# A change to a kernel

A Trainium2 kernel in raw Bass. Each change is traced through the code before it is run; then its result is given, and at the end why.

## The inputs

From the reference program:

~~~python
kernel_name = 'mk_gnn_ffn_d1_gnn_r8_2196e6'
~~~

The reference program's inputs, by name, type and shape:

~~~text
x: float32 [6250, 256]
src: int32 [100000]
dst: int32 [100000]
edge_weight: float32 [100000]
L0_gnn_W: float32 [256, 256]
L0_gnn_b: float32 [256]
L0_ffn_Wr: float32 [256, 8]
L0_ffn_br: float32 [8]
L0_ffn_W1: float32 [8, 256, 512]
L0_ffn_b1: float32 [8, 512]
L0_ffn_W2: float32 [8, 512, 256]
L0_ffn_b2: float32 [8, 256]
L0_ffn_gamma: float32 [256]
L0_ffn_beta: float32 [256]
~~~

## The kernel

This version passes the check below. Parts that the changes do not touch are left out, as marked.

~~~python
import concourse.bass as bass
from concourse import mybir
from contextlib import ExitStack
class Steps:
    def __init__(self, eng, sem):
        self.eng, self.sem, self.base, self.n = eng, sem, 0, 0
    def add(self, ins):
        ins.then_inc(self.sem, 1)
        self.n += 1
        return ins
    def wait(self, n=None):
        self.eng.wait_ge(self.sem, self.base + (self.n if n is None else n))
    def link(self, ins):
        self.add(ins)
        self.wait()
    def at(self, base):
        self.base, self.n = base, 0
def wait_from(eng, sem, value):
    if isinstance(value, int) and value <= 0:
        return
    eng.wait_ge(sem, value)
def gnn_ffn_kernel(nc, x_d, src_d, dst_d, ew_d, W_d, b_d, Wr_d, br_d, W1_d, b1_d, W2_d, b2_d, gamma_d, beta_d, out_d):
# ... lines 23 to 25 left out
    i32 = mybir.dt.int32
# ... lines 27 to 29 left out
    P = 128
    N, D = x_d.shape
    E = src_d.shape[0]
# ... lines 33 to 36 left out
    NT = -(-N // P)
    NFULL = N // P
    TAIL = N - NFULL * P
    G = 8
    Q = -(-E // (G * P))
    QFULL = E // (G * P)
    EREST = E - QFULL * G * P
    EPAD = G * P - EREST
    K = 4
    NB = Q * G // K
    DUMMY = NT * P
    ROWS = DUMMY + P
    PADSRC = DUMMY - 1
# ... lines 50 to 54 left out
    sums_d = [nc.dram_tensor(f"sums{k}_d", [ROWS, D], fp32, kind="Internal").ap() for k in range(K)]
    starts_d = nc.dram_tensor("starts_d", [Q, G // K], i32, kind="Internal").ap()
    with ExitStack() as ctx:
        def sb(name, shape, dt=fp32):
            return ctx.enter_context(nc.sbuf_tensor(name, shape, dt))
        def sem(name):
# ... lines 61 to 67 stand in the diff
        identb = sb("identb", [P, P], bf16)
        ones = sb("ones", [P, P])
        iota = sb("iota", [P, P])
        before = sb("before", [P, P])
        dummyc = sb("dummyc", [P, 1])
        W = sb("W", [P, DC, D])
        b_row = sb("b_row", [1, D])
# ... lines 75 to 78 left out
        dis = sb("dis", [P, NT])
# ... lines 80 to 89 left out
        rows_to = sb("rows_to", [P, S4, K], i32)
        rows_of = sb("rows_of", [P, S4, K], i32)
        nat = sb("nat", [P, 4, G // K])
        starts_i = sb("starts_i", [P, G // K], i32)
        far = sb("far", [P, 2])
        flag_i = sb("flag_i", [P, 1], i32)
# ... lines 96 to 99 left out
        pick_i = sb("pick_i", [1, TOP], i32)
        wtop = sb("wtop", [P, TOP])
        b1s = sb("b1s", [P, TOP, FC])
        with ExitStack() as early:
            arena = early.enter_context(nc.sbuf_tensor("arena", [P, 8192], fp32))
# ... lines 105 to 114 left out
        def part(t, at, shape, dt=fp32):
            n = 1
            for s in shape:
                n *= s
            if dt == bf16:
                n = (n + 1) // 2
            v = t[:, at:at + n]
            if dt != fp32:
                v = v.bitcast(dt)
            if len(shape) == 2:
                v = v.rearrange("p (a b) -> p a b", b=shape[1])
            if len(shape) == 3:
                v = v.rearrange("p (a b c) -> p a b c", b=shape[1], c=shape[2])
            return v
        scratch = hT[:, :, :].rearrange("p c n -> p (c n)")
        GP = G * P
        src_i = part(arena, 0, [GP], i32)
        dst_i = part(arena, GP, [GP], i32)
        w_n = part(arena, 2 * GP, [GP])
        src_n = part(arena, 3 * GP, [GP])
        dst_n = part(arena, 4 * GP, [GP])
# ... lines 136 to 160 stand in the diff
        placed = part(scratch, 6 * GP, [2, K, P])
        mixT = part(scratch, 7 * GP, [2, K, P])
# ... lines 163 to 169 stand in the diff
        y = part(flat, 2 * K * D, [K, D])
        b2s = part(flat, 2 * K * D, [TOP, D])
# ... lines 172 to 178 stand in the diff
        s_pad = sem("s_pad")
        s_src, s_dst, s_ew = sem("s_src"), sem("s_dst"), sem("s_ew")
        s_x0, s_x, s_W, s_wr, s_gb = sem("s_x0"), sem("s_x"), sem("s_W"), sem("s_wr"), sem("s_gb")
        s_const = sem("s_const")
        s_zero = sem("s_zero")
        s_cleared = sem("s_cleared")
        s_dve = sem("s_dve")
        s_var, s_root = sem("s_var"), sem("s_root")
        s_dis = sem("s_dis")
        s_nat = sem("s_nat")
        s_starts, s_starts_d, s_starts_r = sem("s_starts"), sem("s_starts_d"), sem("s_starts_r")
        s_far, s_farall, s_flag = sem("s_far"), sem("s_farall"), sem("s_flag")
        s_turn = sem("s_turn")
# ... lines 192 to 202 stand in the diff
        s_same = sem("s_same")
        s_placed = sem("s_placed")
        s_dup, s_sh, s_to = sem("s_dup"), sem("s_sh"), sem("s_to")
        s_own = sem("s_own")
        s_of = sem("s_of")
# ... lines 208 to 231 left out
        def tiles_of_x(eng, step, all_of_x=False):
            assert (NT - 5) % 4 == 0 and CT >= 5
# ... lines 234 to 239 left out
                    step(4 * i + 3 + m, (3 + m) % 4)
            for t in range(NT - 2, NT):
                step(t, t % 4)
        block = ctx.enter_context(nc.Block())
        x_v = x_d[0:NFULL * P, :].rearrange("(t p) d -> p t d", p=P)
# ... lines 245 to 257 stand in the diff
            sp.wait_ge(s_const, 1)
            sp.dma_start(x[0:TAIL, NFULL, :], x_d[NFULL * P:N, :]).then_inc(s_x, 16)
            sp.wait_ge(s_x, 16 * XCH)
            sp.wait_ge(s_zero, 1)
            for k in range(K):
                v = sums_d[k].rearrange("(p r) d -> p (r d)", p=P)
                n = ROWS * D // P // ZCH
                for c in range(ZCH):
                    sp.dma_start(v[:, c * n:(c + 1) * n], zeros).then_inc(s_cleared, 16)
            sp.wait_ge(s_starts, 1)
            sp.dma_start(starts_d, starts_i[0:Q, :]).then_inc(s_starts_d, 16)
# ... lines 269 to 279 left out
            def windows(i):
                _, starts_of = nc.values_load_multi_w_load_instructions(starts[0:1, bass.ds(i * S4, S4)],
                                                                        engines=(mybir.EngineType.SP,), min_val=0, max_val=N - P)
                for n, at in enumerate(starts_of):
                    wait_from(sp, s_msg, S4 * (i - 1) + n + 1)
                    sp.dma_start(window[:, n * K, :], table_d[bass.ds(at, P), :]).then_inc(s_window[n], 16)
            gathers = sp.value_load(flag_i[0:1, 0:1], min_val=0, max_val=1)
            with sp.If(gathers < 1):
                windows(0)
                with sp.Fori(1, NB // S4) as i:
                    windows(i)
            for k in range(K):
                sp.wait_ge(s_scat[k], 16 * NB)
            def read_back(p, slot, n=2):
                for k in range(K):
                    v = sums_d[k][bass.ds(p * (2 * P), n * P), :] if not isinstance(p, int) else sums_d[k][p * 2 * P:(p * 2 + n) * P, :]
# ... lines 296 to 307 left out
            for e, pick in enumerate(picks):
                sp.dma_start(W1raw[:, e * DC:(e + 1) * DC, :], W1_d[bass.ds(pick, 1), :, :].rearrange("o (c p) f -> p (o c) f", p=P)).then_inc(s_w1[e], 16)
            for e, pick in enumerate(picks):
                sp.dma_start(W2raw[:, e * FC:(e + 1) * FC, :], W2_d[bass.ds(pick, 1), :, :].rearrange("o (c p) n -> p (o c) n", p=P)).then_inc(s_w2[e], 16)
                with nc.allow_non_contiguous_dma(reason="a column of 512 biases"):
                    sp.dma_start(b1s[:, e, :], b1_d[bass.ds(pick, 1), :].rearrange("o (c p) -> p (o c)", p=P)).then_inc(s_b12, 16)
                sp.dma_start(b2s[:, e, :], b2_d[bass.ds(pick, 1), :].broadcast_to([P, D])).then_inc(s_b12, 16)
            with sp.Fori(0, NFULL // K) as i:
                sp.wait_ge(s_y, K * i + K)
                sp.dma_start(out_d[bass.ds(i * (K * P), K * P), :].rearrange("(t p) d -> p t d", p=P), y).then_inc(s_out, 16)
            sp.wait_ge(s_last, 4)
            sp.dma_start(out_d[NFULL * P:N, :], z[0:TAIL, 0, :]).then_inc(s_out, 16)
# ... lines 320 to 327 stand in the diff
            nc.gpsimd.memset(colsum[:, :, NT:NT + 1], 0.0)
            nc.gpsimd.iota(dummyc[:, :], [[0, 1]], base=DUMMY, channel_multiplier=1,
                           allow_small_or_imprecise_dtypes=True).then_inc(s_const, 1)
            nc.gpsimd.memset(eps[:, :], EPS)
            nc.gpsimd.memset(ones[:, :], 1.0).then_inc(s_const, 1)
            nc.gpsimd.memset(half_power[:, :], -0.5).then_inc(s_const, 1)
            nc.gpsimd.memset(ident[:, :], 0.0).then_inc(s_const, 1)
            pool.wait_ge(s_const, 6)
            nc.gpsimd.affine_select(out=ident[:, :], in_=ident[:, :], compare_op=ALU.not_equal, fill=1.0, base=0,
                                    pattern=[[-1, P]], channel_multiplier=1).then_inc(s_const, 1)
            nc.gpsimd.affine_select(out=before[:, :], in_=ones[:, :], compare_op=ALU.is_gt, fill=0.0, base=0,
                                    pattern=[[-1, P]], channel_multiplier=1).then_inc(s_const, 1)
# ... lines 340 to 350 stand in the diff
                nc.gpsimd.tensor_tensor(rstd[:, n:n + m, :], var[:, n:n + m, :],
                                        half_power[:, 0:m].unsqueeze(2), ALU.pow).then_inc(s_root, 1)
            def pool_root(t, m):
                pool.wait_ge(s_var, t + 1)
                wait_from(pool, s_ln, t - 3)
                root(m)
# ... lines 357 to 369 stand in the diff
                v = dis[:, c * CT:(c + 1) * CT]
                nc.gpsimd.tensor_tensor(v, v, half_power[:, 0:CT], ALU.pow).then_inc(s_dis, 1)
            pool.wait_ge(s_cleared, 16 * ZCH * K)
            pool.wait_ge(s_flag, 1)
            def scatter(b, n):
                pool.wait_ge(s_sums, b + 1)
                pool.wait_ge(s_to, b + 1)
                for j in range(K):
                    wait_from(pool, s_scat[j], 16 * b)
                    if not isinstance(b, int):
                        pool.sem_inc(s_go, 1)
                    pool.indirect_dma_start(
                        out=sums_d[j], out_offset=bass.IndirectOffsetOnAxis(ap=rows_to[:, n, j:j + 1], axis=0),
                        in_=sums[:, n * K + j, :], in_offset=None, compute_op=ALU.add).then_inc(s_scat[j], 16)
            def gather(b, n):
                pool.wait_ge(s_of, b + 1)
                wait_from(pool, s_msg, b - S4 + 1)
                if not isinstance(b, int):
                    pool.sem_inc(s_go, 1)
                for j in range(K):
                    pool.indirect_dma_start(
                        out=window[:, n * K + j, :], out_offset=None, in_=table_d,
                        in_offset=bass.IndirectOffsetOnAxis(ap=rows_of[:, n, j:j + 1], axis=0)).then_inc(s_window[n], 16)
            gathers = pool.value_load(flag_i[0:1, 0:1], min_val=0, max_val=1)
            with pool.If(gathers < 1):
                for n in range(S4):
                    scatter(n, n)
                with pool.Fori(1, NB // S4) as i:
                    for n in range(S4):
                        scatter(S4 * i + n, n)
            with pool.Else():
# ... lines 401 to 404 left out
                with pool.Fori(1, NB // S4) as i:
# ... lines 406 to 409 left out
            def pair(slot, turn, n=2):
                pool.wait_ge(s_back[slot], 16 * K * turn)
                a = back[:, slot * K:slot * K + 2, 0:n * D]
                nc.gpsimd.tensor_tensor(a, a, back[:, slot * K + 2:slot * K + 4, 0:n * D], ALU.add).then_inc(s_pair, 1)
# ... lines 414 to 417 left out
            assert NP % SL == 0
# ... lines 419 to 434 left out
            def residual(t, j):
                pool.wait_ge(s_res, t + 1)
                nc.gpsimd.tensor_tensor(z[:, j, :], z[:, j, :], b2c[:, :], ALU.add).then_inc(s_hb, 1)
            def scaled(t, j, i):
                tt = slice(t, t + 1) if isinstance(t, int) else bass.ds(t, 1)
                pool.wait_ge(s_zn, t + 1)
                nc.gpsimd.tensor_tensor(zg[:, j, :], z[:, j, :], gamma[:, :], ALU.mult).then_inc(s_zg, 1)
                pool.wait_ge(s_zg, t + 1)
                pool.sem_inc(s_go, 1)
                nc.gpsimd.tensor_tensor(zg[:, j:j + 1, :], zg[:, j:j + 1, :], x[:, tt, :], ALU.add).then_inc(s_zx, 1)
                pool.wait_ge(s_zx, t + 1)
                wait_from(pool, s_out, 16 * i)
                nc.gpsimd.tensor_tensor(y[:, j, :], zg[:, j, :], beta[:, :], ALU.add).then_inc(s_y, 1)
# ... lines 448 to 453 left out
                    scaled(K * i + j, j, i)
            pool_group(0, K)
            with pool.Fori(1, NFULL // K) as i:
                pool_group(i, K)
            pool.wait_ge(s_var, NT + NP + 1 + NFULL // K + 1)
# ... lines 459 to 485 stand in the diff
            act.dma_start(beta[:, :], beta_d.rearrange("(o n) -> o n", o=1).broadcast_to([P, D])).then_inc(s_gb, 16)
            def xs(t):
                return x[:, slice(t, t + 1) if isinstance(t, int) else bass.ds(t, 1), :]
            def row_sum(t, m):
                nc.scalar.activation(unread.unsqueeze(1), xs(t), ACT.Copy, accum_out=stats[:, m, 0:1]).then_inc(s_mom, 1)
# ... lines 491 to 493 left out
            def row_squares(t, m):
                act.wait_ge(s_mom, 3 * t + 2)
                act.sem_inc(s_tock, 1)
                nc.scalar.activation(unread.unsqueeze(1), xs(t), ACT.Square, bias=mv[:, m, 0:1],
# ... lines 498 to 504 left out
            def support_out(t):
                tt = slice(t, t + 1) if isinstance(t, int) else bass.ds(t, 1)
                act.wait_ge(s_sup, t + 1)
                nc.scalar.copy(h[:, tt, :], bank[2][:, None, 0:D]).then_inc(s_supout, 1)
            def act_rows(t, m):
                ahead = not isinstance(t, int) or t + 2 < NT
# ... lines 511 to 514 left out
                nc.scalar.activation(ln.unsqueeze(1), xs(t), ACT.Identity, bias=shiftm[:, m, :], scale=rstd[:, m, :]).then_inc(s_ln, 1)
                if ahead:
                    row_sum(t + 2, m2)
                if not isinstance(t, int) or t >= 1:
# ... lines 519 to 522 left out
                nc.scalar.copy(lnT, bank[1][:, 0:D].rearrange("p (c n) -> p c n", n=P)).then_inc(s_lnT, 1)
                if ahead:
                    row_squares(t + 2, m2)
                if not isinstance(t, int) or t + 1 < NT:
# ... lines 527 to 533 left out
                    f(t, t)
            row_shift(0, 0)
            tiles_of_x(act, act_rows, all_of_x=True)
            support_out(NT - 1)
            def mix_out(i, n):
                b, q, half, m = S4 * i + n, 2 * i + n // 2, n % 2, n % 2
# ... lines 540 to 546 stand in the diff
            def sums_out(b, n):
                act.wait_ge(s_msg, b + 1)
                for k in range(K):
                    wait_from(act, s_scat[k], 16 * (b - S4 + 1))
                for c in range(2):
                    last = nc.scalar.copy(sums[:, n * K + 2 * c:n * K + 2 * c + 2, :],
                                          bank[4 + 2 * (n % 2) + c][:, :].rearrange("p (k n) -> p k n", n=D))
                last.then_inc(s_sums, 1)
            def act_blocks(i):
                for n in range(S4):
                    mix_out(i, n)
                    if not isinstance(i, int) or S4 * i + n >= 1:
# ... lines 559 to 561 left out
            act.wait_ge(s_cleared, 16 * ZCH * K)
            act_blocks(0)
            act_blocks(1)
            with act.Fori(2, NB // S4) as i:
                act_blocks(i)
            sums_out(NB - 1, S4 - 1)
            for k in range(K):
                act.wait_ge(s_scat[k], 16 * NB)
            def row_norm(p, s, n=2):
                for m in range(n):
                    t = 2 * p + m
                    tt = slice(t, t + 1) if isinstance(t, int) else bass.ds(t, 1)
# ... lines 574 to 576 left out
                    last = nc.scalar.activation(hs[:, 2 * s + m:2 * s + m + 1, :], x[:, tt, :], ACT.Identity,
                                                bias=shiftm[:, 2 * s + m, :], scale=rstd[:, 2 * s + m, :])
                last.then_inc(s_h, 1)
            def row_out(t, s, n=P):
                at = t * P
                act.wait_ge(s_ht, t + 1)
                for c in range(DC):
                    last = nc.scalar.activation(hT[:, c, at:at + n] if isinstance(t, int) else hT[:, c, bass.ds(at, n)],
                                                bank[s][:, c * P:c * P + n], ACT.Copy,
                                                accum_out=colsum[:, c, t:t + 1] if isinstance(t, int) else colsum[:, c, bass.ds(t, 1)])
                if n < P:
                    for c in range(DC):
                        last = nc.scalar.copy(hT[:, c, at + n:at + P], bank[s][:, c * P + n:(c + 1) * P])
# ... lines 590 to 609 left out
            for e in range(TOP):
                act.wait_ge(s_w1[e], 16)
                for c in range(DC):
                    nc.scalar.copy(W1h[:, e, c, :], W1raw[:, e * DC + c, :]).then_inc(s_W1h, 1)
# ... lines 614 to 620 left out
            def gelu(i, n):
                for k in range(TOP * FC):
# ... lines 623 to 625 left out
                    nc.scalar.activation(hid[:, k % 4, 0:n], bank[k % 4][:, 0:n], ACT.Gelu,
# ... lines 627 to 630 left out
                    nc.scalar.copy(hidh[:, k, 0:n], hid[:, k % 4, 0:n]).then_inc(s_hidh, 1)
# ... lines 632 to 636 left out
        def _(dve):
            me = Steps(dve, s_dve)
            dve.wait_ge(s_nat, 1)
            least, most, start, toofar = (nat[0:Q, n, :] for n in range(4))
            nc.vector.tensor_reduce(least, as_blocks(dst_n[0:Q, :]), AX, ALU.min)
            me.link(nc.vector.tensor_reduce(most, as_blocks(dst_n[0:Q, :]), AX, ALU.max))
            me.link(nc.vector.tensor_scalar(start, least, float(N - P), None, ALU.min))
            nc.vector.tensor_copy(starts_i[0:Q, :], start).then_inc(s_starts, 1)
            me.link(nc.vector.tensor_tensor(toofar, most, start, ALU.subtract))
            me.link(nc.vector.tensor_scalar(toofar, toofar, P - 0.5, None, ALU.is_gt))
# ... lines 647 to 652 stand in the diff
            dve.wait_ge(s_const, s_cons)
            me.link(nc.vector.tensor_tensor(as_tiles(tmp_n[0:Q, :]), iota[0:Q, None, :].broadcast_to([Q, G, P]),
# ... lines 655 to 669 stand in the diff
                dve.sem_inc(s_tick, 1)
                me.link(nc.vector.bn_aggr(mv[:, n, :], stats[:, n, :]))
                nc.vector.tensor_scalar(var[:, n, :], mv[:, n, 1:2], EPS, None, ALU.add).then_inc(s_var, 1)
            def normalize(to, of, n):
                return nc.vector.tensor_scalar(to, of, mv[:, n, 0:1], rstd[:, n, :], ALU.subtract, ALU.mult)
            def minus_mean(n, m=1):
                nc.vector.scalar_tensor_tensor(out=shiftm[:, n:n + m, :], in0=mv[:, n:n + m, 0:1], scalar=-1.0,
                                               in1=rstd[:, n:n + m, :], op0=ALU.mult, op1=ALU.mult).then_inc(s_nb, 1)
            def degrees(t, m):
# ... lines 679 to 701 stand in the diff
                v = h[:, c * CT:(c + 1) * CT, :]
                nc.vector.tensor_tensor(v, v, dis[:, c * CT:(c + 1) * CT].unsqueeze(2).broadcast_to([P, CT, D]),
                                        ALU.mult).then_inc(s_scaled, 1)
            def messages(i, n):
                b, q, half, m = S4 * i + n, 2 * i + n // 2, n % 2, n % 2
                qq = slice(q, q + 1) if isinstance(q, int) else bass.ds(q, 1)
                ks = slice(half * K, (half + 1) * K)
# ... lines 709 to 718 stand in the diff
                    last = nc.vector.tensor_tensor_reduce(out=junk[:, m * K + j, :], in0=same[:, m, j, :], in1=before[:, :],
                                                          scale=1.0, scalar=0.0, op0=ALU.mult, op1=ALU.add,
                                                          accum_out=same_before[:, m, j:j + 1])
# ... lines 722 to 733 stand in the diff
            def own_rows(t):
                t1 = bass.ds(t, 1) if not isinstance(t, int) else slice(t, t + 1)
                xt = x[:, t1, :].rearrange("p o d -> p (o d)")
                nc.vector.scalar_tensor_tensor(out=xt, in0=h[:, t1, :].rearrange("p o d -> p (o d)"), scalar=dis[:, t1], in1=xt,
                                               op0=ALU.mult, op1=ALU.add).then_inc(s_own, 1)
            assert NB // S4 == NT
# ... lines 740 to 742 left out
            with dve.Fori(1, NB // S4) as i:
# ... lines 744 to 747 left out
            done = me.base + me.n
            NP = NFULL // 2
            def squares(p, s, n=2):
                dve.wait_ge(s_used, p + 1)
                dve.sem_inc(s_tick, 1)
                for m in range(n):
                    t = 2 * p + m
                    xt = x[:, bass.ds(t, 1) if not isinstance(t, int) else slice(t, t + 1), :].rearrange("p o d -> p (o d)")
                    last = nc.vector.bn_stats(stats[:, 2 * s + m, :], xt)
                me.add(last)
            def moments(s, n=2):
# ... lines 759 to 761 left out
                me.add(last)
            def variances(s, n=2):
                nc.vector.tensor_scalar(var[:, 2 * s:2 * s + n, :], mv[:, 2 * s:2 * s + n, 1:2], EPS, None, ALU.add).then_inc(s_var, 1)
            def new_stats(p, s, n=2):
                tt = bass.ds(2 * p, n) if not isinstance(p, int) else slice(2 * p, 2 * p + n)
# ... lines 767 to 769 left out
                nc.vector.tensor_copy(rowstat[:, tt, 0:1], rstd[:, 2 * s:2 * s + n, :])
                dve.wait_ge(s_nb, NT + p + 1)
                me.add(nc.vector.tensor_copy(rowstat[:, tt, 1:2], shiftm[:, 2 * s:2 * s + n, :]))
            def new_rows(p, slot, n=2, before_it=True, two_before=True):
# ... lines 774 to 777 left out
                one = me.n
# ... lines 779 to 781 left out
                me.wait(one)
# ... lines 783 to 795 left out
            dve.wait_ge(s_to, NB)
            dve.wait_ge(s_mix, NB)
# ... lines 798 to 801 left out
            one = 4
# ... lines 803 to 823 left out
            def split_rows(i, n):
# ... lines 825 to 828 left out
                nc.vector.tensor_tensor(hTl[:, :, 0:n], hT[:, :, cols], hTh[:, :, 0:n].bitcast(fp32), ALU.subtract).then_inc(s_part, 1)
# ... lines 830 to 833 left out
            nc.vector.tensor_scalar(mean_col[:, :], mean_col[:, :], 1.0 / N, None, ALU.mult).then_inc(s_mcol, 1)
# ... lines 835 to 837 left out
            def softmax(of, n, w, to):
                me.link(nc.vector.tensor_reduce(S(0), of, AX, ALU.max))
                nc.vector.tensor_scalar(rt[0:1, 16 + n, 0:w], of, S(0), None, ALU.subtract).then_inc(s_lg, 1)
# ... lines 841 to 863 left out
            dve.wait_ge(s_dve, me.base + me.n)
            nc.vector.tensor_copy(rs[0:1, 10:10 + TOP], rs[0:1, 8:8 + TOP]).then_inc(s_wt, 1)
            for e in range(TOP):
                dve.wait_ge(s_W1h, (e + 1) * DC)
                nc.vector.tensor_tensor(W1l[:, e, :, :], W1raw[:, e * DC:(e + 1) * DC, :], W1h[:, e, :, :].bitcast(fp32),
                                        ALU.subtract).then_inc(s_W1l, 1)
            dve.wait_ge(s_wb, 1)
            nc.vector.tensor_copy(wtop[:, :], bank[4][:, 0:TOP]).then_inc(s_wtop, 1)
# ... lines 872 to 874 left out
            nc.vector.scalar_tensor_tensor(out=b2c[:, :], in0=b2s[:, 1, :], scalar=wtop[:, 1:2], in1=b2c[:, :],
                                           op0=ALU.mult, op1=ALU.add).then_inc(s_b2c, 1)
            for e in range(TOP):
                dve.wait_ge(s_W2h, e + 1)
                v = slice(e * FC, (e + 1) * FC)
                nc.vector.scalar_tensor_tensor(out=W2l[:, v, :], in0=W2raw[:, v, :], scalar=wtop[:, e:e + 1],
                                               in1=W2h[:, v, :].bitcast(fp32), op0=ALU.mult, op1=ALU.subtract).then_inc(s_W2l, 1)
            dve.wait_ge(s_W2l, TOP)
            def residual(t, j):
                t1 = bass.ds(t, 1) if not isinstance(t, int) else slice(t, t + 1)
                wait_from(dve, s_zg, t - K + 1)
                nc.vector.tensor_scalar(z[:, j:j + 1, :], x[:, t1, :], rowstat[:, t1, 0:1].rearrange("p o d -> p (o d)"),
                                        rowstat[:, t1, 1:2].rearrange("p o d -> p (o d)"), ALU.mult, ALU.add).then_inc(s_res, 1)
            def low_part(i, k, n):
# ... lines 889 to 891 left out
                nc.vector.tensor_tensor(hidl[:, k, 0:n], hid[:, k % 4, 0:n], hidh[:, k, 0:n].bitcast(fp32),
                                        ALU.subtract).then_inc(s_hidl, 1)
            def last_sum(t, j):
# ... lines 895 to 897 left out
                nc.vector.tensor_tensor(z[:, j, :], bank[4 + j][:, 0:D], z[:, j, :], ALU.add).then_inc(s_z, 1)
# ... lines 899 to 902 left out
            def last_variances(tiles):
# ... lines 904 to 908 left out
                nc.vector.tensor_scalar(var[:, 4:4 + tiles, :], mv[:, 4:4 + tiles, 1:2], EPS, None, ALU.add).then_inc(s_var, 1)
# ... lines 910 to 914 left out
            def group(i, n, tiles, after):
# ... lines 916 to 928 left out
                assert me.n == 2 * K
# ... lines 930 to 950 left out
            nc.vector.tensor_tensor(z0, z0, b2c[:, :], ALU.add).then_inc(s_last, 1)
# ... lines 952 to 958 left out
            nc.vector.tensor_tensor(z0, z0, gamma[:, :], ALU.mult).then_inc(s_last, 1)
            dve.wait_ge(s_last, 2)
            nc.vector.tensor_tensor(z0, z0, x[:, NFULL, :], ALU.add).then_inc(s_last, 1)
            dve.wait_ge(s_last, 3)
            nc.vector.tensor_tensor(z0, z0, beta[:, :], ALU.add).then_inc(s_last, 1)
        @block.tensor
        def _(pe):
            mm = nc.tensor.matmul
            pe.wait_ge(s_const, s_cons)
            for n, of in enumerate((dst_n, w_n, src_n, place_n)):
# ... lines 969 to 975 stand in the diff
                    pe.wait_ge(s_far, 1)
                    mm(bank[7][:, 0:1], ones[0:Q, :], far[0:Q, 0:1], start=True, stop=True).then_inc(s_farall, 1)
                    pe.wait_ge(s_nat, 3)
                for half in range(2):
                    to = bank[2 * (n % 2) + half]
                    if n >= 2:
                        pe.wait_ge(s_turned, 2 * (n - 2) + half + 1)
                    for j in range(K):
                        last = nc.tensor.transpose(to[:, j * Q:(j + 1) * Q], of[0:Q, (half * K + j) * P:(half * K + j + 1) * P],
                                                   ident[0:Q, 0:Q])
                    last.then_inc(s_turn, 1)
# ... lines 987 to 998 stand in the diff
                pe.wait_ge(s_ln, t + 1)
                for c in range(DC):
                    last = nc.tensor.transpose(bank[1][:, c * P:(c + 1) * P], ln[:, c * P:(c + 1) * P], ident[:, :])
                last.then_inc(s_lnt, 1)
                if not isinstance(t, int) or t >= 1:
# ... lines 1004 to 1016 stand in the diff
                pick = identb[0:Q, bass.ds(i, 1)] if not isinstance(i, int) else identb[0:Q, i:i + 1]
                pick = pick.broadcast_to([Q, P])
                mm(to, pick, src_hi[0:Q, half * K * P:(half + 1) * K * P], start=True, stop=False)
                mm(to, pick, src_lo[0:Q, half * K * P:(half + 1) * K * P], start=False, stop=True).then_inc(s_row, 1)
            def mix(b, half):
                pe.wait_ge(s_same, b + 1)
                pe.wait_ge(s_placed, b + 1)
                wait_from(pe, s_mixT, b - 1)
                for j in range(K):
                    last = mm(bank[2 + half][:, j * P:(j + 1) * P], placed[:, half, j, :], same[:, half, j, :],
                              start=True, stop=True)
                last.then_inc(s_mix, 1)
            def msgs(b, n, turn, gathered):
# ... lines 1030 to 1032 left out
                for j in range(K):
                    c = j % 2
                    last = mm(bank[4 + 2 * (n % 2) + j // 2][:, c * D:(c + 1) * D], mixT[:, n % 2, j, :],
# ... lines 1036 to 1040 left out
            def pe_blocks(i, gathered):
                for n in range(S4):
                    b, q = S4 * i + n, 2 * i + n // 2
                    wait_from(pe, s_same, b - 1)
                    src_rows(q, n % 2)
                    if not isinstance(i, int) or b >= 1:
                        mix(b - 1, (n - 1) % 2)
                    if not isinstance(i, int) or b >= 2:
                        msgs(b - 2, (n - 2) % S4, i + n // 2, gathered)
            def pe_messages(gathered):
                pe_blocks(0, gathered)
                with pe.Fori(1, NB // S4) as i:
                    pe_blocks(i, gathered)
                mix(NB - 1, 1)
                msgs(NB - 2, S4 - 2, NB // S4, gathered)
                msgs(NB - 1, S4 - 1, NB // S4, gathered)
# ... lines 1057 to 1062 left out
            pe.wait_ge(s_sums, NB)
# ... lines 1064 to 1084 left out
            mm(bank[4][:, 0:TOP], ones[0:1, :], rs[0:1, 10:10 + TOP], start=True, stop=True).then_inc(s_wb, 1)
# ... lines 1086 to 1137 left out
~~~

## The check

Each version is built for the chip and then run in the instruction-level simulator with its race detector on. The run must end, and the outputs must be finite and agree with the reference within bounds. A version can fail by a data race, a semaphore race, a deadlock, NaN or inf, wrong values, a read of memory that it has not written, or a refusal by the build. The simulator fills memory that was never written with NaN and refuses most reads of bytes that still belong to an earlier tile.

## Change 1, to the kernel above

~~~diff
--- before.py
+++ after.py
@@ -61,7 +61,7 @@
             return ctx.enter_context(nc.semaphore(name))
         x = sb("x", [P, NT, D])
         hT = sb("hT", [P, DC, NT * P])
-        edge = sb("edge", [P, 4, G, Q])
+        edge = sb("edge", [P, 4, Q, G])
         src_hi = sb("src_hi", [P, G * P], bf16)
         src_lo = sb("src_lo", [P, G * P], bf16)
         ident = sb("ident", [P, P])
@@ -136,25 +136,36 @@
         place_n = part(arena, 5 * GP, [GP])
         tmp_i = part(arena, 6 * GP, [GP], i32)
         tmp_n = part(arena, 7 * GP, [GP])
-        dstT = part(scratch, 0, [G, Q])
+        dstT = part(scratch, 0, [Q, G])
         G2 = 2 * G
         assert Q == 2 * NT
-        dst_hi = part(scratch, GP, [NT, G2], bf16)
-        dst_lo = part(scratch, GP + GP // 2, [NT, G2], bf16)
-        w3 = part(scratch, 2 * GP, [3, NT, G2], bf16)
-        rest = part(scratch, 4 * GP, [G, Q])
-        tmpT_i = part(scratch, 5 * GP, [G, Q], i32)
-        tmpT2_i = part(scratch, 6 * GP, [G, Q], i32)
+        RL, RH = 4, 2
+        LA, HA = P // RL, -(-NT // RH)
+        HI = HA * RH
+        dst_lo = part(scratch, GP, [NT, G2, RL], bf16)
+        dst_hi = part(scratch, GP + Q * G * RL // 2, [NT, G2, RH], bf16)
+        w3 = part(scratch, GP + Q * G * (RL + RH) // 2, [3, NT, G2 * RH], bf16)
+        temps = GP + Q * G * (RL + 4 * RH) // 2
+        tmpT_i = part(scratch, temps, [Q * G], i32)
+        tmpT2_i = part(scratch, temps + Q * G, [Q * G], i32)
+        rest = part(scratch, temps + 2 * Q * G, [Q, G])
+        assert temps + 3 * Q * G <= 8 * GP
         ln = part(scratch, 8 * GP, [D])
         lnT = part(scratch, 8 * GP + D, [DC, P])
         unread = part(scratch, 8 * GP + 2 * D, [D])
         ZCH = 10
         zeros = part(scratch, 9 * GP, [ROWS * D // P // ZCH])
         starts = part(scratch, 9 * GP + ROWS * D // P // ZCH, [NB], i32)
-        iota16 = part(arena, 0, [P, G2], bf16)
-        oh_lo = [part(arena, GP * (1 + n), [P, G2], bf16) for n in range(2)]
-        oh_hi = [part(arena, 3 * GP + 512 * n, [NT, G2], bf16) for n in range(2)]
-        oh_w = [part(arena, 4 * GP + 1280 * n, [3, NT, G2], bf16) for n in range(2)]
+        iota_hi = part(scratch, 9 * GP + ROWS * D // P // ZCH + NB + 8, [HA, G2 * RH], bf16)
+        left = 9 * GP + ROWS * D // P // ZCH + NB + 8 + HI * G2 // 2
+        b_rest = part(scratch, left, [D])
+        b3 = part(scratch, left + D, [3, D], bf16)
+        onesb = part(scratch, left + D + 3 * D // 2, [P], bf16)
+        iota_lo = part(arena, 6 * GP, [LA, G2 * RL], bf16)
+        oh_lo = [part(arena, GP * n, [LA, G2 * RL], bf16) for n in range(2)]
+        oh_hi = [part(arena, 2 * GP + HI * G2 // 2 * n, [HA, G2 * RH], bf16) for n in range(2)]
+        oh_w = [part(arena, 2 * GP + HI * G2 + 3 * HI * G2 // 2 * n, [3, HA, G2 * RH], bf16) for n in range(2)]
+        assert 2 * GP + 4 * HI * G2 <= 6 * GP
         window = part(arena, 0, [S4 * K, D])
         sums = part(arena, S4 * K * D, [S4 * K, D])
         same = part(scratch, 5 * GP, [2, K, P])
@@ -163,7 +174,7 @@
         junk = part(scratch, 8 * GP, [2 * K, P])
         SL = 4
         back = part(arena, 0, [SL * K, 2 * D])
-        flat = edge[:, :, :, :].rearrange("p a g q -> p (a g q)")
+        flat = edge[:, :, :, :].rearrange("p a q g -> p (a q g)")
         hs = part(flat, 0, [4, D])
         z = part(flat, 0, [K, D])
         zg = part(flat, K * D, [K, D])
@@ -172,7 +183,7 @@
         W1raw = hid[:, :, :]
         W2raw = part(flat, 0, [TOP * FC, D])
         srcT, placeT, wT, shiftT = (edge[:, n, :, :] for n in range(4))
-        by_g = lambda v: v.rearrange("p t (u g) -> p g (t u)", g=G)
+        chunks = lambda v, ks, qq: v[:, qq, ks].rearrange("p o k -> p k o")
         as_tiles = lambda v: v.rearrange("p (g j) -> p g j", j=P)
         as_blocks = lambda v: v.rearrange("p (u j) -> p u j", j=K * P)
         bank = [ctx.enter_context(nc.psum_tensor(f"bank{n}", [P, 512], fp32)) for n in range(8)]
@@ -192,11 +203,13 @@
         s_turned = sem("s_turned")
         s_split = sem("s_split")
         s_w3, s_rest = sem("s_w3"), sem("s_rest")
+        s_dst_lo, s_dst_x = sem("s_dst_lo"), sem("s_dst_x")
+        s_b3 = sem("s_b3")
         s_ln, s_lnt, s_lnT = sem("s_ln"), sem("s_lnt"), sem("s_lnT")
         s_sup, s_supout = sem("s_sup"), sem("s_supout")
         s_mom = sem("s_mom")
         s_nb = sem("s_nb")
-        s_hi, s_oh, s_ohp, s_deg = sem("s_hi"), sem("s_oh"), sem("s_ohp"), sem("s_deg")
+        s_hi, s_oh, s_deg = sem("s_hi"), sem("s_oh"), sem("s_deg")
         s_degall = sem("s_degall")
         s_scaled, s_table = sem("s_scaled"), sem("s_table")
         s_row = sem("s_row")
@@ -245,13 +258,18 @@
         table_v = table_d[0:NFULL * P, :].rearrange("(t p) d -> p t d", p=P)
         @block.sync
         def _(sp):
-            for d, v, s in ((dst_d, dst_i, s_dst), (src_d, src_i, s_src), (ew_d, w_n, s_ew)):
-                if s is s_src:
-                    sp.wait_ge(s_pad, 2)
-                sp.dma_start(v[0:QFULL, :], d[0:QFULL * GP].rearrange("(q c) -> q c", c=GP)).then_inc(s, 16)
-                sp.dma_start(v[QFULL:Q, 0:EREST], d[QFULL * GP:E].rearrange("(q c) -> q c", q=1)).then_inc(s, 16)
-                if s is s_dst:
-                    sp.dma_start(dst_i[QFULL:Q, EREST:GP], dst_d[E - EPAD:E].rearrange("(q c) -> q c", q=1)).then_inc(s, 16)
+            QW = QFULL // 16 * 16
+            whole = lambda d: d[0:QW * GP].rearrange("(q c) -> q c", c=GP)
+            one = lambda d, lo, hi: d[lo:hi].rearrange("(q c) -> q c", q=1)
+            sp.dma_start(dst_i[0:QW, :], whole(dst_d)).then_inc(s_dst, 16)
+            sp.dma_start(dst_i[QW:QFULL, :], one(dst_d, QW * GP, QFULL * GP)).then_inc(s_dst, 16)
+            sp.dma_start(dst_i[QFULL:Q, 0:EREST], one(dst_d, QFULL * GP, E)).then_inc(s_dst, 16)
+            sp.dma_start(dst_i[QFULL:Q, EREST:GP], one(dst_d, E - EPAD, E)).then_inc(s_dst, 16)
+            sp.dma_start(src_i[0:QW, :], whole(src_d)).then_inc(s_src, 16)
+            sp.wait_ge(s_pad, 2)
+            for d, v, s in ((ew_d, w_n, s_ew), (src_d, src_i, s_src)):
+                sp.dma_start(v[QW:QFULL, :], one(d, QW * GP, QFULL * GP)).then_inc(s, 16)
+                sp.dma_start(v[QFULL:Q, 0:EREST], one(d, QFULL * GP, E)).then_inc(s, 16)
             for c in range(1, XCH):
                 last = min((c + 1) * CT, NFULL)
                 sp.dma_start(x[:, c * CT:last, :], x_v[:, c * CT:last, :]).then_inc(s_x, 16)
@@ -320,8 +338,9 @@
             sp.wait_ge(s_out, 16 * (NFULL // K + 1))
         @block.gpsimd
         def _(pool):
-            nc.gpsimd.memset(src_i, PADSRC).then_inc(s_pad, 1)
-            nc.gpsimd.memset(w_n, 0.0).then_inc(s_pad, 1)
+            QW = QFULL // 16 * 16
+            nc.gpsimd.memset(src_i[QW:Q, EREST:GP], PADSRC).then_inc(s_pad, 1)
+            nc.gpsimd.memset(w_n[QW:Q, EREST:GP], 0.0).then_inc(s_pad, 1)
             nc.gpsimd.memset(x[:, NFULL, :], 0.0).then_inc(s_const, 1)
             nc.gpsimd.iota(iota[:, :], [[1, P]], base=0, channel_multiplier=0,
                            allow_small_or_imprecise_dtypes=True).then_inc(s_const, 1)
@@ -340,11 +359,19 @@
             pool.wait_ge(s_const, 8)
             nc.gpsimd.tensor_copy(identb[:, :], ident[:, :]).then_inc(s_const, 1)
             nc.gpsimd.memset(zeros, 0.0).then_inc(s_zero, 1)
-            pool.wait_ge(s_nat, 2)
-            nc.gpsimd.iota(iota16, [[1, P], [0, G2]], base=0, channel_multiplier=0,
+            nc.gpsimd.iota(iota_lo.rearrange("p a (c r) -> p a c r", r=RL), [[RL, LA], [0, G2], [1, RL]], base=0, channel_multiplier=0,
                            allow_small_or_imprecise_dtypes=True).then_inc(s_zero, 1)
-            pool.wait_ge(s_w3, 1)
-            nc.gpsimd.tensor_tensor(rest, wT, by_g(w3[:, 0, :, :]), ALU.subtract).then_inc(s_rest, 1)
+            nc.gpsimd.iota(iota_hi.rearrange("p a (c r) -> p a c r", r=RH), [[RH, HA], [0, G2], [1, RH]], base=0, channel_multiplier=0,
+                           allow_small_or_imprecise_dtypes=True).then_inc(s_zero, 1)
+            nc.gpsimd.memset(onesb[0:1, :], 1.0).then_inc(s_b3, 1)
+            pool.wait_ge(s_W, 32)
+            nc.gpsimd.tensor_copy(b3[0:1, 0, :], b_row[0:1, :]).then_inc(s_b3, 1)
+            pool.wait_ge(s_b3, 2)
+            nc.gpsimd.tensor_tensor(b_rest[0:1, :], b_row[0:1, :], b3[0:1, 0, :], ALU.subtract).then_inc(s_b3, 1)
+            pool.wait_ge(s_b3, 3)
+            nc.gpsimd.tensor_copy(b3[0:1, 1, :], b_rest[0:1, :]).then_inc(s_b3, 1)
+            pool.wait_ge(s_b3, 4)
+            nc.gpsimd.tensor_tensor(b3[0:1, 2, :], b_rest[0:1, :], b3[0:1, 1, :], ALU.subtract).then_inc(s_b3, 1)
             pool.wait_ge(s_split, 1)
             nc.gpsimd.tensor_tensor(src_lo[0:Q, :], src_n[0:Q, :], src_hi[0:Q, :], ALU.subtract).then_inc(s_split, 1)
             def root(n, m=1):
@@ -357,13 +384,7 @@
             def pool_rows(t, m):
                 if not isinstance(t, int) or t + 1 < NT:
                     pool_root(t + 1, (m + 1) % 4)
-                pool.wait_ge(s_hi, t + 1)
-                wait_from(pool, s_deg, t - 1)
-                tt = bass.ds(t, 1) if not isinstance(t, int) else slice(t, t + 1)
-                nc.gpsimd.tensor_tensor(oh_w[m % 2][:, 2, :, :], oh_hi[m % 2], w3[:, 2, tt, :].broadcast_to([P, NT, G2]),
-                                        ALU.mult).then_inc(s_ohp, 1)
             pool_root(0, 0)
-            pool.wait_ge(s_w3, 3)
             tiles_of_x(pool, pool_rows)
             pool.wait_ge(s_dis, 1)
             for c in range(XCH):
@@ -459,27 +480,33 @@
             root(4)
         @block.scalar
         def _(act):
-            act.wait_ge(s_pad, 2)
+            QW = QFULL // 16 * 16
+            act.dma_start(w_n[0:QW, :], ew_d[0:QW * GP].rearrange("(q c) -> q c", c=GP)).then_inc(s_ew, 16)
             act.dma_start(x[:, 0:CT, :], x_v[:, 0:CT, :]).then_inc(s_x0, 16)
-            act.wait_ge(s_dst, 48)
-            nc.scalar.copy(dst_n[0:Q, :], dst_i[0:Q, :]).then_inc(s_nat, 1)
             act.dma_start(W[:, :, :], W_d.rearrange("(c p) n -> p c n", p=P)).then_inc(s_W, 16)
             act.dma_start(b_row[0:1, :], b_d.rearrange("(o n) -> o n", o=1)).then_inc(s_W, 16)
-            act.wait_ge(s_src, 32)
+            act.wait_ge(s_dst, 64)
+            nc.scalar.copy(dst_n[0:Q, :], dst_i[0:Q, :]).then_inc(s_nat, 1)
+            act.wait_ge(s_src, 48)
             nc.scalar.copy(src_n[0:Q, :], src_i[0:Q, :]).then_inc(s_nat, 1)
+            def split_w(n, of):
+                nc.scalar.copy(w3[:, n, :, :].rearrange("p t (c r) -> p (t c) r", r=RH),
+                               of.rearrange("p q g -> p (q g)").unsqueeze(2).broadcast_to([P, Q * G, RH])).then_inc(s_w3, 1)
             for n, to in enumerate((dstT, wT, srcT, placeT)):
                 for half in range(2):
                     act.wait_ge(s_turn, 2 * n + half + 1)
-                    nc.scalar.copy(to[:, half * K:(half + 1) * K, :],
-                                   bank[2 * (n % 2) + half][:, 0:K * Q].rearrange("p (g q) -> p g q", q=Q)).then_inc(s_turned, 1)
+                    nc.scalar.copy(to[:, :, half * K:(half + 1) * K],
+                                   bank[2 * (n % 2) + half][:, 0:K * Q].rearrange("p (g q) -> p q g", q=Q)).then_inc(s_turned, 1)
                 if n == 1:
                     act.wait_ge(s_turned, 4)
-                    nc.scalar.copy(by_g(w3[:, 0, :, :]), wT).then_inc(s_w3, 1)
+                    split_w(0, wT)
+                    act.wait_ge(s_dst_lo, 1)
+                    nc.scalar.copy(dst_lo.rearrange("p t c r -> p (t c) r"),
+                                   tmpT_i.unsqueeze(2).broadcast_to([P, Q * G, RL])).then_inc(s_dst_x, 1)
+                    act.wait_ge(s_rest, 1)
+                    split_w(1, rest)
                     act.wait_ge(s_nat, 2)
                     nc.scalar.copy(src_hi[0:Q, :], src_n[0:Q, :]).then_inc(s_split, 1)
-                if n == 2:
-                    act.wait_ge(s_rest, 1)
-                    nc.scalar.copy(by_g(w3[:, 1, :, :]), rest).then_inc(s_w3, 1)
             act.dma_start(Wr[:, :, :], Wr_d.rearrange("(c p) n -> p c n", p=P)).then_inc(s_wr, 16)
             act.dma_start(rt[0:1, 0, :], br_d.rearrange("(o n) -> o n", o=1)).then_inc(s_wr, 16)
             act.dma_start(gamma[:, :], gamma_d.rearrange("(o n) -> o n", o=1).broadcast_to([P, D])).then_inc(s_gb, 16)
@@ -540,7 +567,7 @@
                 ks = slice(half * K, (half + 1) * K)
                 qq = slice(q, q + 1) if isinstance(q, int) else bass.ds(q, 1)
                 wait_from(act, s_msg, S4 * (i - 1) + n + 1)
-                nc.scalar.copy(rows_of[:, n, :].unsqueeze(2), dstT[:, ks, qq]).then_inc(s_of, 1)
+                nc.scalar.copy(rows_of[:, n, :].unsqueeze(2), chunks(dstT, ks, qq)).then_inc(s_of, 1)
                 act.wait_ge(s_mix, b + 1)
                 wait_from(act, s_msg, b - 1)
                 nc.scalar.copy(mixT[:, m, :, :], bank[2 + m][:, :].rearrange("p (k n) -> p k n", n=P)).then_inc(s_mixT, 1)
@@ -647,6 +674,16 @@
             nc.vector.tensor_reduce(far[0:Q, 0:1], toofar, AX, ALU.add).then_inc(s_far, 1)
             me.link(nc.vector.tensor_tensor(as_blocks(place_n[0:Q, :]), as_blocks(dst_n[0:Q, :]),
                                             start.unsqueeze(2).broadcast_to([Q, G // K, K * P]), ALU.subtract))
+            dve.wait_ge(s_turned, 2)
+            me.link(nc.vector.tensor_copy(tmpT2_i, dstT.rearrange("p q g -> p (q g)")))
+            nc.vector.tensor_scalar(tmpT_i, tmpT2_i, 127, None, ALU.bitwise_and).then_inc(s_dst_lo, 1)
+            me.link(nc.vector.tensor_scalar(tmpT2_i, tmpT2_i, 7, None, ALU.arith_shift_right))
+            nc.vector.tensor_copy(dst_hi.rearrange("p t c r -> p (t c) r"),
+                                  tmpT2_i.unsqueeze(2).broadcast_to([P, Q * G, RH])).then_inc(s_dst_x, 1)
+            dve.wait_ge(s_w3, 1)
+            heads = lambda n: w3[:, n, :, :].rearrange("p t (c r) -> p (t c) r", r=RH)
+            nc.vector.tensor_tensor(rest.rearrange("p q g -> p (q g)").unsqueeze(2), wT.rearrange("p q g -> p (q g)").unsqueeze(2),
+                                    heads(0)[:, :, 0:1], ALU.subtract).then_inc(s_rest, 1)
             dve.wait_ge(s_farall, 1)
             me.link(nc.vector.tensor_scalar(far[:, 1:2], bank[7][:, 0:1], 0.5, None, ALU.is_gt))
             nc.vector.tensor_copy(flag_i[:, :], far[:, 1:2]).then_inc(s_flag, 1)
@@ -655,15 +692,10 @@
                                             as_tiles(place_n[0:Q, :]), ALU.subtract))
             nc.vector.scalar_tensor_tensor(out=place_n[0:Q, :], in0=tmp_n[0:Q, :], scalar=far[0:Q, 1:2],
                                            in1=place_n[0:Q, :], op0=ALU.mult, op1=ALU.add).then_inc(s_nat, 1)
-            dve.wait_ge(s_turned, 2)
-            me.link(nc.vector.tensor_copy(tmpT_i, dstT))
-            me.link(nc.vector.tensor_scalar(tmpT2_i, tmpT_i, 7, None, ALU.arith_shift_right))
-            me.link(nc.vector.tensor_copy(by_g(dst_hi), tmpT2_i))
-            me.link(nc.vector.tensor_scalar(tmpT2_i, tmpT_i, 127, None, ALU.bitwise_and))
-            me.link(nc.vector.tensor_copy(by_g(dst_lo), tmpT2_i))
             dve.wait_ge(s_w3, 2)
             dve.wait_ge(s_rest, 1)
-            nc.vector.tensor_tensor(by_g(w3[:, 2, :, :]), rest, by_g(w3[:, 1, :, :]), ALU.subtract).then_inc(s_w3, 1)
+            nc.vector.tensor_tensor(heads(2), rest.rearrange("p q g -> p (q g)").unsqueeze(2).broadcast_to([P, Q * G, RH]),
+                                    heads(1), ALU.subtract).then_inc(s_w3, 1)
             def statistics(of, n):
                 dve.sem_inc(s_tick, 1)
                 me.link(nc.vector.bn_stats(stats[:, n, :], of))
@@ -679,23 +711,23 @@
                 m = m % 2
                 tt = slice(t, t + 1) if isinstance(t, int) else bass.ds(t, 1)
                 wait_from(dve, s_deg, t - 1)
-                wait_from(dve, s_ohp, t - 1)
-                nc.vector.tensor_tensor(oh_hi[m], iota16[:, 0:NT, :], dst_hi[:, tt, :].broadcast_to([P, NT, G2]),
-                                        ALU.is_equal).then_inc(s_hi, 1)
-                nc.vector.tensor_tensor(oh_lo[m], iota16, dst_lo[:, tt, :].broadcast_to([P, P, G2]), ALU.is_equal)
+                hi_t = dst_hi[:, tt, :, :].rearrange("p t c r -> p t (c r)")
+                lo_t = dst_lo[:, tt, :, :].rearrange("p t c r -> p t (c r)")
+                nc.vector.tensor_tensor(oh_hi[m], iota_hi, hi_t.broadcast_to([P, HA, G2 * RH]), ALU.is_equal).then_inc(s_hi, 1)
+                nc.vector.tensor_tensor(oh_lo[m], iota_lo, lo_t.broadcast_to([P, LA, G2 * RL]), ALU.is_equal)
                 dve.wait_ge(s_hi, t + 1)
-                for n in range(2):
-                    last = nc.vector.tensor_tensor(oh_w[m][:, n, :, :], oh_hi[m], w3[:, n, tt, :].broadcast_to([P, NT, G2]),
-                                                   ALU.mult)
-                last.then_inc(s_oh, 1)
-            dve.wait_ge(s_zero, 2)
+                nc.vector.tensor_tensor(oh_w[m], oh_hi[m].unsqueeze(1).broadcast_to([P, 3, HA, G2 * RH]),
+                                        w3[:, :, tt, :].broadcast_to([P, 3, HA, G2 * RH]), ALU.mult).then_inc(s_oh, 1)
+            dve.wait_ge(s_zero, 3)
+            dve.wait_ge(s_w3, 3)
+            dve.wait_ge(s_dst_x, 2)
             dve.wait_ge(s_turn, 8)
             dve.wait_ge(s_split, 2)
             tiles_of_x(dve, degrees)
             dve.wait_ge(s_degall, 1)
             me.link(nc.vector.tensor_scalar(dis[:, :], bank[0][:, 0:NT], 1.0, None, ALU.add))
-            me.link(nc.vector.tensor_tensor(dis[:, :], dis[:, :], bank[0][:, NT:2 * NT], ALU.add))
-            nc.vector.tensor_tensor(dis[:, :], dis[:, :], bank[0][:, 2 * NT:3 * NT], ALU.add).then_inc(s_dis, 1)
+            me.link(nc.vector.tensor_tensor(dis[:, :], dis[:, :], bank[0][:, HI:HI + NT], ALU.add))
+            nc.vector.tensor_tensor(dis[:, :], dis[:, :], bank[0][:, 2 * HI:2 * HI + NT], ALU.add).then_inc(s_dis, 1)
             dve.wait_ge(s_supout, NT)
             for c in range(XCH):
                 dve.wait_ge(s_dis, c + 2)
@@ -709,10 +741,10 @@
                 wait_from(dve, s_mix, b - 1)
                 dve.wait_ge(s_row, b + 1)
                 nc.vector.tensor_tensor(same[:, m, :, :], bank[m][:, :].rearrange("p (k n) -> p k n", n=P),
-                                        srcT[:, ks, qq].broadcast_to([P, K, P]), ALU.is_equal).then_inc(s_same, 1)
+                                        chunks(srcT, ks, qq).broadcast_to([P, K, P]), ALU.is_equal).then_inc(s_same, 1)
                 for j in range(K):
-                    last = nc.vector.tensor_scalar(placed[:, m, j, :], iota[:, :], placeT[:, half * K + j, qq],
-                                                   wT[:, half * K + j, qq], ALU.is_equal, ALU.mult)
+                    last = nc.vector.tensor_scalar(placed[:, m, j, :], iota[:, :], placeT[:, qq, half * K + j],
+                                                   wT[:, qq, half * K + j], ALU.is_equal, ALU.mult)
                 last.then_inc(s_placed, 1)
                 dve.wait_ge(s_same, b + 1)
                 for j in range(K):
@@ -722,12 +754,12 @@
                 last.then_inc(s_dup, 1)
                 dve.wait_ge(s_dup, b + 1)
                 nc.vector.scalar_tensor_tensor(out=shift[:, m, :].unsqueeze(2), in0=same_before[:, m, :].unsqueeze(2),
-                                               scalar=0.5, in1=shiftT[:, ks, qq], op0=ALU.is_gt, op1=ALU.mult).then_inc(s_sh, 1)
+                                               scalar=0.5, in1=chunks(shiftT, ks, qq), op0=ALU.is_gt, op1=ALU.mult).then_inc(s_sh, 1)
                 dve.wait_ge(s_sh, b + 1)
                 for k in range(K):
                     wait_from(dve, s_scat[k], 16 * (b - S4 + 1))
                 nc.vector.tensor_tensor(rows_to[:, n, :].unsqueeze(2), shift[:, m, :].unsqueeze(2),
-                                        srcT[:, ks, qq], ALU.add).then_inc(s_to, 1)
+                                        chunks(srcT, ks, qq), ALU.add).then_inc(s_to, 1)
             dve.wait_ge(s_turned, 8)
             me.link(nc.vector.tensor_scalar(shiftT, srcT, -1.0, dummyc[:, 0:1], ALU.mult, ALU.add))
             dve.wait_ge(s_cleared, 16 * ZCH * K)
@@ -969,7 +1001,7 @@
                 if n == 0:
                     pe.wait_ge(s_nat, 1)
                 if n == 1:
-                    pe.wait_ge(s_ew, 32)
+                    pe.wait_ge(s_ew, 48)
                 if n == 2:
                     pe.wait_ge(s_nat, 2)
                 if n == 3:
@@ -987,12 +1019,14 @@
             pe.wait_ge(s_turned, 8)
             pe.wait_ge(s_zero, 1)
             pe.wait_ge(s_W, 32)
-            mm(bank[0][:, 0:3 * NT], zeros[:, 0:P], zeros[:, 0:3 * NT], start=True, stop=False, skip_group_check=True)
+            pe.wait_ge(s_b3, 5)
+            mm(bank[0][:, 0:3 * HI], zeros[:, 0:P], zeros[:, 0:3 * HI], start=True, stop=False, skip_group_check=True)
             def one_hots(t, m):
                 pe.wait_ge(s_oh, t + 1)
-                pe.wait_ge(s_ohp, t + 1)
-                for g in range(G2):
-                    last = mm(bank[0][:, 0:3 * NT], oh_lo[m][:, :, g], oh_w[m][:, :, :, g], start=False,
+                lo_c = oh_lo[m].rearrange("p a (c r) -> p a c r", r=RL)
+                w_c = oh_w[m].rearrange("p n a (c r) -> p (n a) c r", r=RH)
+                for c in range(G2):
+                    last = mm(bank[0][:, 0:3 * HI], lo_c[:, :, c, :], w_c[:, :, c, :], start=False,
                               stop=False, skip_group_check=True)
                 last.then_inc(s_deg, 1)
             def pe_rows(t, m):
@@ -1004,13 +1038,14 @@
                     one_hots(t - 1, (m - 1) % 2)
                 pe.wait_ge(s_lnT, t + 1)
                 wait_from(pe, s_supout, t)
-                mm(bank[2][:, 0:D], ones[0:1, :], b_row[0:1, :], start=True, stop=False)
+                for n in range(3):
+                    mm(bank[2][:, 0:D], onesb[0:1, :], b3[0:1, n, :], start=(n == 0), stop=False)
                 for c in range(DC):
                     last = mm(bank[2][:, 0:D], lnT[:, c, :], W[:, c, :], start=False, stop=(c == DC - 1))
                 last.then_inc(s_sup, 1)
             tiles_of_x(pe, pe_rows)
             one_hots(NT - 1, (NT - 1) % 2)
-            mm(bank[0][:, 0:3 * NT], zeros[:, 0:P], zeros[:, 0:3 * NT], start=False, stop=True,
+            mm(bank[0][:, 0:3 * HI], zeros[:, 0:P], zeros[:, 0:3 * HI], start=False, stop=True,
                skip_group_check=True).then_inc(s_degall, 1)
             def src_rows(i, half):
                 to = bank[half][:, :]
~~~

### Trace

1. Hunks in order.
   - `edge` becomes `[P, 4, Q, G]`.
   - `dstT`, `dst_lo`, `dst_hi`, `w3`, the temps and `rest` are laid out anew in `scratch`. `iota_hi`, `b_rest`, `b3`, `onesb` are added there; `iota_lo`, `oh_lo`, `oh_hi`, `oh_w` are laid out anew in `arena`.
   - `by_g` goes and `chunks` comes. `s_dst_lo`, `s_dst_x`, `s_b3` are added; `s_ohp` goes.
   - Edge loads are split at QW, with one on the ACT queue. `s_dst` ends at 64, `s_src` and `s_ew` at 48.
   - Pool: smaller pad memsets, two iotas, a bias split into bf16 parts; its share of `oh_w` is removed.
   - ACT: `split_w`, the `dst_lo` copy, transposed copies out of banks 0 to 3.
   - DVE: the index split moves earlier, there is one `oh_w` product, and dis columns step by HI.
   - PE: one-hots with 3-D operands, three bf16 bias matmuls, 3*HI columns of bank 0.

2. Sizes. `c * D` in a 512-word bank gives D=256, so DC=2. NT must satisfy (NT-5)%4==0, NFULL/2 divisible by 4, and (NT+1)*256 divisible by 10. With `scratch` holding more than 9*GP words, NT=49 fits: Q=98, NB=196, `hT` 12544 words, QFULL=97, QW=96, HA=25, HI=50, LA=32.

3. Do the scratch pieces overlap?
   - `dstT` 0..784; `dst_lo` 1024..2592 (49*16*4 bf16); `dst_hi` 2592..3376; `w3` 3376..5728.
   - temps=1024+784*12/2=5728, so `tmpT_i` ends at 6512, `tmpT2_i` at 7296, `rest` at 8080, below 8192.
   - `zeros` 9216..10496, `starts` to 10692, `iota_hi` 10700..11100, `b_rest` to 11356, `b3` to 11740, `onesb` to 11804, below 12544.
   
   They are disjoint. `same`, `placed`, `mixT` reuse 5120..8192, but only after the degree phase on the DVE. `dstT` at 0..784 stays live for `rows_of` and nothing covers it.

4. Arena: `oh_lo` 0..2048, `oh_hi` 2048..2848, `oh_w` 2848..5248, `iota_lo` 6144..7168. These sit on `src_i`, `dst_i`, `w_n`, `src_n`, `dst_n`, part of `place_n`, and `tmp_i`. Does the DVE overwrite anything still being read? It waits `s_turn` 8 (all PE transposes done) and `s_split` 2 (the last reads of `src_n`), and the ACT copies of `dst_i` and `src_i` precede those. `iota_lo` is written with no wait now, but no printed line uses `tmp_i`. The later `sums` writes over it follow the messages.

5. Loads. `dst_i[QW:QFULL]` is one row, 96, matching `q=1`. Pad memsets cover partitions 96 and 97, columns EREST..GP, starting at partition 96. Row 96 is then overwritten by a DMA issued after `sp.wait_ge(s_pad, 2)`; rows 0..95 go earlier and do not touch the memsets. Row 97 is made of the DMA part and the pad part. Counts: four DMAs make 64 on `s_dst`; 1+2 make 48 on `s_src`; one ACT plus two SP make 48 on `s_ew`. The pads reach PE and ACT through the SP DMAs that waited `s_pad`.

6. Can the early chain lock?
   - PE n=0 needs `s_nat` 1, from ACT after `s_dst`. n=1 needs only `s_ew`. ACT copies four halves, then `split_w(0, wT)` puts `s_w3` at 1 and waits `s_dst_lo`.
   - DVE, after `s_far`, waits `s_turned` 2, converts, and raises `s_dst_lo`. It then waits `s_w3` 1 and raises `s_rest`, which frees ACT's `split_w(1, rest)`.
   - PE n=2 needs `s_nat` 2 and `s_turned` 1 and 2. PE n=3 needs `s_far`, runs the bank 7 matmul, and waits `s_nat` 3, which DVE gives after `s_farall`.
   - DVE then needs `s_w3` 2, given by ACT without any need of n=3.
   
   No cycle appears. `s_nat`'s third increment cannot precede ACT's second, since `s_farall` follows PE's wait on 2.

7. DVE in-place shift: `tensor_scalar(tmpT2_i, tmpT2_i, 7, ...)` follows the unlinked `bitwise_and` that reads `tmpT2_i`. Is that a race? Each read after a write here is linked: the copy into `tmpT2_i` by `me.link`, `tmpT_i` to ACT by `s_dst_lo`, the shift by `me.link`; the shift's overwrite of what the `bitwise_and` reads is not.

8. Index order. `tmpT2_i` is flat q*8+g; q=2t+u gives t*16+u*8+g, the (t c) index with G2=16. So `dst_hi`, `dst_lo` and `w3` agree. ACT's `"p (g q) -> p q g"` on Q*K=392 columns gives [P,98,4], equal to `to[:, :, half*K:...]`. `heads(n)` is [P,784,2]; the subtraction uses column 0 of duplicated values. The three parts are value, rest, rest of rest, as before.

9. Degrees, t=0: `hi_t` [P,1,32] spread over 25, `lo_t` [P,1,64] over 32, `w3[:, :, tt, :]` [P,3,1,32] over [3,25,32]. `oh_hi` is reread after `s_hi` t+1. At t=2 `s_deg` 1 frees slot 0; at t=48 `s_deg` 47 covers t=46. With pool's share gone, no printed wait on `s_ohp` remains, and one DVE instruction writes all of `oh_w` and raises `s_oh`. `s_zero` 3, `s_w3` 3 and `s_dst_x` 2 precede the loop.

10. PE. `lo_c[:, :, c, :]` is [P,32,4], so M=128 with m=4a+r, and `iota_lo` holds 4a+r. `w_c[:, :, c, :]` is [P,75,2], 150 columns at n*50+2a+r, and `iota_hi` holds 2a+r. Bank 0 takes 150 words, and dis reads 0:49, 50:99, 100:149, which matches. Is a 3-D stationary operand legal? The SBUF page allows step/count pairs after dim 0, and the bf16 starts are 8-byte and 4-byte aligned. Whether the builder wants a flat stationary operand the Trainium skill does not say; this is the residual risk.

11. Bias: `s_b3` climbs 1..5 with a wait before each dependent Pool step, all on partition 0. `pe.wait_ge(s_b3, 5)` comes before the first use. Only n=0 has start=True in bank 2; the next two and the fp32 products accumulate. `s_W` 32 comes from ACT DMAs issued before any ACT wait, so Pool cannot stall on it for ever.

12. Messages: `chunks` gives [P,4,1] and `placeT[:, qq, half*K+j]` gives [P,1], the shapes the consumers need. Pool's `pool_rows` keeps only the root, gated by `s_var` and `s_ln`. At t=48 it is empty.

13. Weighing: no wrong count or wrong index was found. The riskiest new access is `oh_w` and `oh_lo` over the edge buffers, closed by `dve.wait_ge(s_turn, 8)` and `dve.wait_ge(s_split, 2)`. A build refusal of the 3-D stationary operand stays possible but unlikely. The forecast is that it should pass.

Verdict before the run: it passes the check (chance of passing: 80 in 100).

### Result

The version was refused by the build.

~~~text
AssertionError: matmul: the stationary operand (lhsT) lowers to [[16384, 128], [64, 32], [1, 4]], which must be a [K, M] pattern with exactly one free dimension (got 3 dims including the partition dim); slice or rearrange lhsT so its free dims merge (the compiler back end: "RHS AP can only have one free dimension")
  line 1046, in _: tiles_of_x(pe, pe_rows)
  line 248, in tiles_of_x: step(t, t)
  line 1038, in pe_rows: one_hots(t - 1, (m - 1) % 2)
  line 1029, in one_hots: last = mm(bank[0][:, 0:3 * HI], lo_c[:, :, c, :], w_c[:, :, c, :], start=False,
~~~

## Why change 1 failed

Another version passed the same check. Against the failing version (the hunks that bear on the fault; 2 others are left out):

~~~diff
--- before.py
+++ after.py
@@ -139,13 +139,13 @@
         dstT = part(scratch, 0, [Q, G])
         G2 = 2 * G
         assert Q == 2 * NT
-        RL, RH = 4, 2
-        LA, HA = P // RL, -(-NT // RH)
+        RH = 2
+        HA = -(-NT // RH)
         HI = HA * RH
-        dst_lo = part(scratch, GP, [NT, G2, RL], bf16)
-        dst_hi = part(scratch, GP + Q * G * RL // 2, [NT, G2, RH], bf16)
-        w3 = part(scratch, GP + Q * G * (RL + RH) // 2, [3, NT, G2 * RH], bf16)
-        temps = GP + Q * G * (RL + 4 * RH) // 2
+        dst_lo = part(scratch, GP, [NT, G2], bf16)
+        dst_hi = part(scratch, GP + Q * G // 2, [NT, G2 * RH], bf16)
+        w3 = part(scratch, GP + Q * G * (1 + RH) // 2, [3, NT, G2 * RH], bf16)
+        temps = GP + Q * G * (1 + 4 * RH) // 2
         tmpT_i = part(scratch, temps, [Q * G], i32)
         tmpT2_i = part(scratch, temps + Q * G, [Q * G], i32)
         rest = part(scratch, temps + 2 * Q * G, [Q, G])
@@ -161,8 +161,8 @@
         b_rest = part(scratch, left, [D])
         b3 = part(scratch, left + D, [3, D], bf16)
         onesb = part(scratch, left + D + 3 * D // 2, [P], bf16)
-        iota_lo = part(arena, 6 * GP, [LA, G2 * RL], bf16)
-        oh_lo = [part(arena, GP * n, [LA, G2 * RL], bf16) for n in range(2)]
+        iota_lo = part(arena, 6 * GP, [P, G2], bf16)
+        oh_lo = [part(arena, GP * n, [P, G2], bf16) for n in range(2)]
         oh_hi = [part(arena, 2 * GP + HI * G2 // 2 * n, [HA, G2 * RH], bf16) for n in range(2)]
         oh_w = [part(arena, 2 * GP + HI * G2 + 3 * HI * G2 // 2 * n, [3, HA, G2 * RH], bf16) for n in range(2)]
         assert 2 * GP + 4 * HI * G2 <= 6 * GP
@@ -359,7 +361,7 @@
             pool.wait_ge(s_const, 8)
             nc.gpsimd.tensor_copy(identb[:, :], ident[:, :]).then_inc(s_const, 1)
             nc.gpsimd.memset(zeros, 0.0).then_inc(s_zero, 1)
-            nc.gpsimd.iota(iota_lo.rearrange("p a (c r) -> p a c r", r=RL), [[RL, LA], [0, G2], [1, RL]], base=0, channel_multiplier=0,
+            nc.gpsimd.iota(iota_lo, [[1, P], [0, G2]], base=0, channel_multiplier=0,
                            allow_small_or_imprecise_dtypes=True).then_inc(s_zero, 1)
             nc.gpsimd.iota(iota_hi.rearrange("p a (c r) -> p a c r", r=RH), [[RH, HA], [0, G2], [1, RH]], base=0, channel_multiplier=0,
                            allow_small_or_imprecise_dtypes=True).then_inc(s_zero, 1)
@@ -501,8 +503,7 @@
                     act.wait_ge(s_turned, 4)
                     split_w(0, wT)
                     act.wait_ge(s_dst_lo, 1)
-                    nc.scalar.copy(dst_lo.rearrange("p t c r -> p (t c) r"),
-                                   tmpT_i.unsqueeze(2).broadcast_to([P, Q * G, RL])).then_inc(s_dst_x, 1)
+                    nc.scalar.copy(dst_lo.rearrange("p t c -> p (t c)"), tmpT_i).then_inc(s_dst_x, 1)
                     act.wait_ge(s_rest, 1)
                     split_w(1, rest)
                     act.wait_ge(s_nat, 2)
@@ -711,10 +712,9 @@
                 m = m % 2
                 tt = slice(t, t + 1) if isinstance(t, int) else bass.ds(t, 1)
                 wait_from(dve, s_deg, t - 1)
-                hi_t = dst_hi[:, tt, :, :].rearrange("p t c r -> p t (c r)")
-                lo_t = dst_lo[:, tt, :, :].rearrange("p t c r -> p t (c r)")
+                hi_t = dst_hi[:, tt, :]
                 nc.vector.tensor_tensor(oh_hi[m], iota_hi, hi_t.broadcast_to([P, HA, G2 * RH]), ALU.is_equal).then_inc(s_hi, 1)
-                nc.vector.tensor_tensor(oh_lo[m], iota_lo, lo_t.broadcast_to([P, LA, G2 * RL]), ALU.is_equal)
+                nc.vector.tensor_tensor(oh_lo[m], iota_lo, dst_lo[:, tt, :].broadcast_to([P, P, G2]), ALU.is_equal)
                 dve.wait_ge(s_hi, t + 1)
                 nc.vector.tensor_tensor(oh_w[m], oh_hi[m].unsqueeze(1).broadcast_to([P, 3, HA, G2 * RH]),
                                         w3[:, :, tt, :].broadcast_to([P, 3, HA, G2 * RH]), ALU.mult).then_inc(s_oh, 1)
@@ -1023,10 +1023,9 @@
             mm(bank[0][:, 0:3 * HI], zeros[:, 0:P], zeros[:, 0:3 * HI], start=True, stop=False, skip_group_check=True)
             def one_hots(t, m):
                 pe.wait_ge(s_oh, t + 1)
-                lo_c = oh_lo[m].rearrange("p a (c r) -> p a c r", r=RL)
                 w_c = oh_w[m].rearrange("p n a (c r) -> p (n a) c r", r=RH)
                 for c in range(G2):
-                    last = mm(bank[0][:, 0:3 * HI], lo_c[:, :, c, :], w_c[:, :, c, :], start=False,
+                    last = mm(bank[0][:, 0:3 * HI], oh_lo[m][:, :, c], w_c[:, :, c, :], start=False,
                               stop=False, skip_group_check=True)
                 last.then_inc(s_deg, 1)
             def pe_rows(t, m):
~~~

The message names the pair of operand and rule. `one_hots` passes `lo_c[:, :, c, :]` as the stationary operand, with `lo_c = oh_lo[m].rearrange("p a (c r) -> p a c r", r=RL)`. `oh_lo` is `[LA, G2 * RL]` = [32, 64] bf16, so fixing `c` leaves 32 groups of step 64, each with 4 elements of step 1. The printed `[[16384, 128], [64, 32], [1, 4]]` is exactly that; 16384 is one `arena` row of 8192 words counted in bf16.

The two free dims could merge only if the outer step were 4 × 1. It is 64, so they stay two, and the builder asserts one. That M = 32 × 4 = 128 fits the array does not help. The deciding rule, one free dim for `lhsT`, comes from the message. The moving operand `w_c[:, :, c, :]` also has two free dims, [32, 75] and [1, 2], and the passing version keeps it.

The repair drops `RL`: `oh_lo` and `iota_lo` become `[P, G2]`, the iota pattern `[[1, P], [0, G2]]`, `dst_lo` unreplicated, and the operand `oh_lo[m][:, :, c]`, one dim of step 16 and count 128. That cures it rather than hiding it. The kernel before the change used the same form, `oh_lo[m][:, :, g]`, and was protected by it.

On a chip. The build refuses this version, so no program exists and nothing reaches a chip.

The trace in hindsight. Step 10 reached the right place: "Is a 3-D stationary operand legal?" It answered from the SBUF page, which gives the general encoding of step/count pairs after dim 0. The step then called this "the residual risk", and step 13 still called a refusal "unlikely" without evidence.

The code offered a sign. The old `oh_lo[m][:, :, g]`, `lnT[:, c, :]`, `placed[:, half, j, :]` and `zeros[:, 0:P]` are all stationary operands with at most one stepped free dim. The old moving operand `oh_w[m][:, :, :, g]` shows two indexed dims, but their steps of NT × 16 and 16 with inner count NT merge into one. So both operands of the new call were new in kind, and the build refused the stationary one. Computing the steps, 64 and 1 with inner count 4, shows the two dims cannot merge.

To carry over. When a change re-lays a matmul's stationary operand, write out its step/count pairs and check that the free dims merge into one; a two-dim moving operand in the same call proves nothing for `lhsT`.
